# Moving the preparation of the first feed-forward slot (transpose, rounding and remainder of its rows through PSUM bank 6) to an earlier trip of the attention loop

A Trainium2 kernel in raw Bass, reviewed for correctness before it was run.

## The reference

~~~python
import numpy as np
import jax
import jax.numpy as jnp
def _softmax(x, axis=-1):
    return jax.nn.softmax(x, axis=axis)
def _gelu(x):
    return jax.nn.gelu(x, approximate=True)
def _silu(x):
    return jax.nn.silu(x)
def _sigmoid(x):
    return jax.nn.sigmoid(x)
def _layernorm(x, axis=-1, eps=1e-05):
    m = jnp.mean(x, axis=axis, keepdims=True)
    v = jnp.var(x, axis=axis, keepdims=True)
    return (x - m) / jnp.sqrt(v + eps)
def _scatter_add(tgt, idx, src, axis=0):
    return tgt.at[idx].add(src)
def _segment_sum(src, seg, n):
    return jax.ops.segment_sum(src, seg, n)
kernel_name = 'mk_seq_preln_d1_jaxref_r4_bfeaa9'
def setup_inputs(seed: int=0):
    np.random.seed(seed)
    _w = jnp.asarray
    def _L0_attn_setup():
        import jax, jax.numpy as jnp
        import numpy as np
        from jax import lax
        DIM = 256
        B, N = (4, 1024)
        def _rmsnorm(x, gamma):
            scale = jnp.asarray(x.shape[-1], x.dtype) ** 0.5
            norm = jnp.sqrt(jnp.sum(x * x, axis=-1, keepdims=True))
            return x / jnp.maximum(norm, 1e-12) * scale * gamma
        key = jax.random.key(seed)
        k1, k2 = jax.random.split(key)
        x = jax.random.normal(k1, (B, N, DIM), dtype=jnp.float32)
        w_qkva = jax.random.normal(k2, (3 * DIM, DIM), dtype=jnp.float32) * DIM ** (-0.5)
        gamma = jnp.ones((DIM,), dtype=jnp.float32)
        return {'x': x, 'w_qkva': w_qkva, 'gamma': gamma}
    _L0_attn_in = _L0_attn_setup()
    def _L0_ffn_setup():
        import jax, jax.numpy as jnp
        import numpy as np
        D_MODEL = 256
        HIDDEN = 1024
        NUM_ROUTED = 7
        TOP_K = 2
        def _swiglu(x_flat, wg, wu, wd):
            g = jnp.einsum('nd,edh->enh', x_flat, wg)
            u = jnp.einsum('nd,edh->enh', x_flat, wu)
            h = jax.nn.silu(g) * u
            return jnp.einsum('enh,ehd->end', h, wd)
        key = jax.random.key(seed)
        ks = jax.random.split(key, 8)
        s = 0.02
        return {'x': jax.random.normal(ks[0], (4, 512, D_MODEL), jnp.float32), 'router_w': jax.random.normal(ks[1], (NUM_ROUTED, D_MODEL), jnp.float32) * s, 'w_gate': jax.random.normal(ks[2], (NUM_ROUTED, D_MODEL, HIDDEN), jnp.float32) * s, 'w_up': jax.random.normal(ks[3], (NUM_ROUTED, D_MODEL, HIDDEN), jnp.float32) * s, 'w_down': jax.random.normal(ks[4], (NUM_ROUTED, HIDDEN, D_MODEL), jnp.float32) * s, 'sw_gate': jax.random.normal(ks[5], (1, D_MODEL, HIDDEN), jnp.float32) * s, 'sw_up': jax.random.normal(ks[6], (1, D_MODEL, HIDDEN), jnp.float32) * s, 'sw_down': jax.random.normal(ks[7], (1, HIDDEN, D_MODEL), jnp.float32) * s}
    _L0_ffn_in = _L0_ffn_setup()
    _d = {'L0_attn_x': _L0_attn_in['x'], 'L0_attn_w_qkva': _L0_attn_in['w_qkva'], 'L0_attn_gamma': _L0_attn_in['gamma'], 'L0_ffn_router_w': _L0_ffn_in['router_w'], 'L0_ffn_w_gate': _L0_ffn_in['w_gate'], 'L0_ffn_w_up': _L0_ffn_in['w_up'], 'L0_ffn_w_down': _L0_ffn_in['w_down'], 'L0_ffn_sw_gate': _L0_ffn_in['sw_gate'], 'L0_ffn_sw_up': _L0_ffn_in['sw_up'], 'L0_ffn_sw_down': _L0_ffn_in['sw_down']}
    _x0 = _d['L0_attn_x']
    _d['L0_attn_x'] = jax.random.normal(jax.random.fold_in(jax.random.key(seed), 1), (4, 1024, 256), dtype=_x0.dtype)
    del _x0
    return _d
def reference(L0_attn_x, L0_attn_w_qkva, L0_attn_gamma, L0_ffn_router_w, L0_ffn_w_gate, L0_ffn_w_up, L0_ffn_w_down, L0_ffn_sw_gate, L0_ffn_sw_up, L0_ffn_sw_down):
    def _L0_attn_ref(x, w_qkva, gamma):
        import jax, jax.numpy as jnp
        import numpy as np
        from jax import lax
        DIM = 256
        B, N = (4, 1024)
        def _rmsnorm(x, gamma):
            scale = jnp.asarray(x.shape[-1], x.dtype) ** 0.5
            norm = jnp.sqrt(jnp.sum(x * x, axis=-1, keepdims=True))
            return x / jnp.maximum(norm, 1e-12) * scale * gamma
        h = _rmsnorm(x, gamma)
        qkva = jnp.einsum('bnd,ed->bne', h, w_qkva)
        q, kv, a = jnp.split(qkva, 3, axis=-1)
        a = jax.nn.sigmoid(a)
        def binary_operator(e_i, e_j):
            a_i, kv_i = e_i
            a_j, kv_j = e_j
            return (a_j * a_i, a_j * kv_i + kv_j)
        _, y = lax.associative_scan(binary_operator, (a, kv), axis=1)
        return q * y
    def _L0_ffn_ref(x, router_w, w_gate, w_up, w_down, sw_gate, sw_up, sw_down):
        import jax, jax.numpy as jnp
        import numpy as np
        D_MODEL = 256
        HIDDEN = 1024
        NUM_ROUTED = 7
        TOP_K = 2
        def _swiglu(x_flat, wg, wu, wd):
            g = jnp.einsum('nd,edh->enh', x_flat, wg)
            u = jnp.einsum('nd,edh->enh', x_flat, wu)
            h = jax.nn.silu(g) * u
            return jnp.einsum('enh,ehd->end', h, wd)
        orig_shape = x.shape
        x_flat = x.reshape(-1, orig_shape[-1])
        N = x_flat.shape[0]
        logits = x_flat @ router_w.T
        top_vals, top_idx = jax.lax.top_k(logits, TOP_K)
        top_w = jax.nn.softmax(top_vals, axis=-1)
        combine = jnp.sum(jax.nn.one_hot(top_idx, NUM_ROUTED, dtype=x.dtype) * top_w[..., None], axis=1)
        routed_out = _swiglu(x_flat, w_gate, w_up, w_down)
        mixed = jnp.einsum('end,ne->nd', routed_out, combine)
        shared_out = _swiglu(x_flat, sw_gate, sw_up, sw_down)
        mixed = mixed + jnp.mean(shared_out, axis=0)
        return mixed.reshape(orig_shape)
    x = L0_attn_x
    x = x + _L0_attn_ref(_layernorm(x, axis=-1), L0_attn_w_qkva, L0_attn_gamma)
    x = x + _L0_ffn_ref(_layernorm(x, axis=-1), L0_ffn_router_w, L0_ffn_w_gate, L0_ffn_w_up, L0_ffn_w_down, L0_ffn_sw_gate, L0_ffn_sw_up, L0_ffn_sw_down)
    return x
_drawn_inputs = setup_inputs
def setup_inputs(seed=0):
    import zlib
    import numpy as np
    out = dict(_drawn_inputs(seed))
    spreads = {'L0_attn_gamma': (1.0, 0.2)}
    factors = {'L0_ffn_router_w': 4.691,
     'L0_ffn_w_gate': 3.991,
     'L0_ffn_w_up': 3.944,
     'L0_ffn_w_down': 3.948,
     'L0_ffn_sw_gate': 2.85,
     'L0_ffn_sw_up': 2.817,
     'L0_ffn_sw_down': 2.818}
    for name, (base, spread) in spreads.items():
        noise = np.random.default_rng([zlib.crc32(name.encode()), seed]).standard_normal(out[name].shape)
        drawn = base * np.exp(spread * noise) if base else spread * noise
        out[name] = jnp.asarray(drawn.astype(out[name].dtype))
    for name, factor in factors.items():
        out[name] = (out[name] * factor).astype(out[name].dtype)
    return out
~~~

## The kernel before

This version passed the check below.

Parts that the change does not touch are left out, as marked.

~~~python
from contextlib import ExitStack
import concourse.bass as bass
from concourse import mybir
F32 = mybir.dt.float32
F32R = mybir.dt.float32r
F16 = mybir.dt.float16
I32 = mybir.dt.int32
ALU = mybir.AluOpType
ACT = mybir.ActivationFunctionType
AX_X = mybir.AxisListType.X
P = 128
SLOT = 256
EPS = 1e-5
TINY2 = 1e-24
FLOOR = EPS * TINY2 / 256
LOWEST = -3.0e38
def preln_scan_moe_kernel(nc, x, w_qkva, gamma, router_w, w_gate, w_up, w_down,
                          sw_gate, sw_up, sw_down, out):
    B, S, D = x.shape
    E, _, H = w_gate.shape
    N = B * S
    TILES = N // P
    CH = 512
    CT = CH // P
    NC = N // CH
    KD = D // P
    JH = H // P
    EP = 8
    TOP = 2
    ST = SLOT // P
    SHARED = N // SLOT
    SBN = 4
    SA = SHARED - SBN
    BLOCKS = (TOP * N + E * (P - 1)) // P
    NS = E - 1
    ROUTED = (BLOCKS - NS + 1) // 2
    QUAD = 2 * SLOT
    QUADS = 12
    PAIRED = ROUTED - 2 * QUADS
    TURNS = QUADS + PAIRED
    AT_PAIRS, FULL = QUADS * QUAD, ROUTED * SLOT
    THR = N // P
    COLS = NS + ROUTED * ST
    R0 = SA + NS
    LONES = list(range(SA, R0))
    assert SA == 12 and R0 % 2 == 0 and NS % 2 == 0 and TURNS % 2 == 0
    assert PAIRED == 8 and E <= PAIRED and COLS >= BLOCKS
    GT = 8
    T0 = SA * ST
    BATCH = 4
    BATCHES = T0 // BATCH
    OWN = TOP * ST
    OWN_TILES = (4, 4, 4, 5, 7, 8)
    MIXED = [TOP * OWN_TILES[b] + BATCH * (b + 1) for b in range(BATCHES)]
    assert OWN_TILES[-1] == SBN * ST
    assert BATCHES == 6 and SBN == 4
    CHUNKS = TOP * TILES // GT
    PAIRS = JH // 2
    WPART = KD * H
# ... lines 60 to 62 left out
    z_dram = nc.dram_tensor("z_rows", [N, D], F32).ap()
    sorted_dram = nc.dram_tensor("sorted_rows", [COLS * P, D], F32).ap()
    y_dram = nc.dram_tensor("expert_rows", [TOP * N + COLS * P, D], F32).ap()
    BK = 32
    NBK = P // BK
    LD = 16 * NBK
# ... lines 69 to 74 left out
    with ExitStack() as ctx:
# ... lines 76 to 137 left out
        GROUPS = TOP * TILES // 16
# ... lines 139 to 176 left out
        DESC, NUMBERS = iota_f[:, 0:EP], iota_f[0:1, EP:EP + TURNS]
        GROUP_AT, VALUES = iota_f[:, 40:40 + GROUPS], iota_f[:, 48:64]
# ... lines 179 to 196 left out
        ps = ctx.enter_context(nc.psum_tensor("ps", [P, 8, 512], F32))
        def sem(name):
            return ctx.enter_context(nc.semaphore(name))
# ... lines 200 to 235 left out
        z_out = [sem(f"z_out{g}") for g in range(NC)]
        z_ld = sem("z_ld")
        zT_psum = sem("zT_psum")
        zT_ready = sem("zT_ready")
        lg_psum = sem("lg_psum")
        lg_ready = sem("lg_ready")
        hot_made = sem("hot_made")
        hot_used = sem("hot_used")
        listed = sem("listed")
        hot = sem("hot")
        pre_psum = sem("pre_psum")
        gap_ready = sem("gap_ready")
        mix_ready = sem("mix_ready")
        routed = sem("routed")
        y_free = sem("y_free")
        gath = [sem("gath0"), sem("gath1")]
        x_put = [sem("x_put0"), sem("x_put1")]
        x_ld = [sem("x_ld0"), sem("x_ld1")]
        xT_psum = sem("xT_psum")
        xhi_ready = sem("xhi_ready")
        x_split = sem("x_split")
        whi_ready = [sem(f"whi_ready{k}") for k in range(3)]
        wlo_ready = [sem(f"wlo_ready{k}") for k in range(3)]
        gu_psum = sem("gu_psum")
        silu_ready = sem("silu_ready")
        gated = sem("gated")
        hhi_ready = sem("hhi_ready")
        h_ready = sem("h_ready")
        down_psum = sem("down_psum")
        down_free = sem("down_free")
        half_added = sem("half_added")
        y_half = sem("y_half")
        y_out = [sem("y_out0"), sem("y_out1")]
        got_in = [sem(f"got_in{b}") for b in range(BATCHES)]
        own_in = [sem(f"own_in{j}") for j in range(SBN)]
        weighed = sem("weighed")
        summed = sem("summed")
        mixed = sem("mixed")
        outs = sem("outs")
        PARTS = (2, 1, 0)
        PART_A = PARTS[0]
        PART_BANKS = (0, 1, 6)
        WARM = (14, 4)
        NB0 = R0 + ROUTED
        def slot_of(i):
            return LONES[i] if i < NS else R0 + i - NS
        def lones_before(n):
            return sum(k < n for k in LONES)
        def blocks_of(i):
            return 1 if i < NS else ST
        def col_of(i):
            return i if i < NS else NS + (i - NS) * ST
        def signals(i):
            return 16 * sum(blocks_of(k) for k in range(i % 2, i + 1, 2))
        def h32_of(par, early):
            return h32_early[:, par, :, :] if early else ps[:, 7, :].rearrange("p (j n) -> p j n", j=2)
        def unit(t, h):
            return t[:, h // 2, :, h % 2 * SLOT:(h % 2 + 1) * SLOT]
        def loads_of(b, r):
            return 16 * (r // 2 + (1 if b else 2))
        block = ctx.enter_context(nc.Block())
        def raw_rows(gate, up, down):
            return (gate.rearrange("(p k) h -> p k h", p=P), up.rearrange("(p k) h -> p k h", p=P),
                    down.rearrange("(j p) d -> p j d", p=P))
        def parts_of(w):
            return [w[:, 0, :].rearrange("p (k h) -> p k h", k=KD),
                    w[:, 1, :].rearrange("p (k h) -> p k h", k=KD),
                    w[:, 2, :].rearrange("p (j d) -> p j d", j=JH)]
        @block.sync
        def _(sp):
            for half in range(2):
                ts = slice(half * CT // 2, (half + 1) * CT // 2)
                sp.dma_start(resid[:, ts, :], x_t[:, ts, :]).then_inc(x_half[half], 16)
            w_v = w_qkva.rearrange("(e p) d -> p e d", p=P)
            for part in PARTS:
                es = slice(part * KD, (part + 1) * KD)
                sp.dma_start(w_nat[:, es, :], w_v[:, es, :]).then_inc(w_in[part], 16)
            for g in range(1, NC):
                sp.dma_start(resid[:, g * CT:(g + 1) * CT, :], x_t[:, g * CT:(g + 1) * CT, :]
                             ).then_inc(x_in[g], 16)
            def load_x(n, slot, dram, par):
                sp.wait_ge(xT_psum, n + 1)
                for a in range(NBK):
# ... lines 319 to 354 left out
            def put_x(i):
                sp.wait_ge(gath[i % 2], signals(i))
                if i < NS:
                    sp.dma_start(sorted_dram[i * P:(i + 1) * P], x_stage[:, i % 2, 0, :]).then_inc(x_put[i % 2], 16)
                else:
                    sp.dma_start(rows_of(sorted_dram, i - NS + NS // ST), x_stage[:, i % 2, :, :]
                                 ).then_inc(x_put[i % 2], 16)
            def load_sorted(i):
# ... lines 363 to 365 left out
                for a in range(NBK):
                    if i < NS:
                        sp.dma_start(x_rows[a * BK:(a + 1) * BK, n % 2, 0:P // BK, :], piece_of(sorted_dram, i, P, a)
                                     ).then_inc(x_ld[n % 2], 16)
                    else:
                        sp.dma_start(x_rows[a * BK:(a + 1) * BK, n % 2, :, :],
                                     piece_of(sorted_dram, i - NS + NS // ST, SLOT, a)).then_inc(x_ld[n % 2], 16)
# ... lines 373 to 429 left out
            for j in range(PAIRED):
                r, n, u = QUADS + j, R0 + 2 * QUADS + j, j % 2
                load_down(r + 1, 1 - u, n, shared_rows if r + 1 == TURNS else None)
                if r + 2 <= TURNS:
                    load_gate_up(r + 2, u, n + 1, shared_rows if r + 2 == TURNS else None)
                v = n + 4 - R0
                if v < ROUTED:
                    put_and_load(v, u, v // 2)
                else:
                    load_x(n + 4, SA + v - ROUTED, z_dram, u)
            def store_tiles(t0, t1):
# ... lines 441 to 481 left out
        def _(pool):
# ... lines 483 to 510 left out
            def scales1(g):
                ts = slice(g * CT, (g + 1) * CT)
                if g < 2:
                    pool.wait_ge(mv1_ready, g + 1)
                else:
                    pool.wait_ge(mv1_taken, g + 1)
                    step(pool.tensor_scalar(var1[:, ts], mv1[:, ts, 1], FLOOR, None, ALU.max))
# ... lines 518 to 605 left out
        def _(act):
            for k, (dst, src) in enumerate((
                    (g_nat[:, :], gamma.rearrange("(k p) -> k p", p=P)),
                    (r_nat[:, :], router_w))):
                act.dma_start(dst, src).then_inc(small_in, 16)
            def h_rows(g):
                act.wait_ge(scaled1, g + 1)
                for t in range(g * CT, (g + 1) * CT):
# ... lines 614 to 618 left out
            def prepare(nth, part):
# ... lines 620 to 622 left out
                for k in range(KD):
                    last = act.activation(wT_32[:, part, k, :], ps[:, PART_BANKS[nth], k * D:(k + 1) * D],
                                          ACT.Identity, scale=gT[:, k:k + 1])
                last.then_inc(wT_scaled, 1)
                act.wait_ge(wT_scaled, nth + 1)
                act.activation(wT_hi[:, part, :, :], wT_32[:, part, :, :], ACT.Copy).then_inc(wT_rounded, 1)
            def x_hi(n, h):
                act.wait_ge(xT_psum, n + 3)
                act.activation(unit(xs_hi, h), ps[:, 6, :].rearrange("p (k n) -> p k n", k=KD),
                               ACT.Copy).then_inc(xhi_ready, 1)
            def z_rows(g):
                act.wait_ge(scaled2, g + 1)
                for t in range(g * CT, (g + 1) * CT):
                    last = act.activation(z_all[:, t, :], resid[:, t, :], ACT.Identity,
                                          scale=scale2[:, t:t + 1], bias=bias2[:, t:t + 1])
                last.then_inc(z_ready, 1)
            def h_hi_part(g):
                act.wait_ge(hT_psum, g + 1)
                if g >= 2:
                    act.wait_ge(q_psum, g - 1)
                bank = 0 if g else 4
                act.activation(hT_hi[:, g % 2, 0, :], ps[:, bank, :], ACT.Copy).then_inc(hT_half, 1)
                act.activation(hT_hi[:, g % 2, 1, :], ps[:, bank + 1, :], ACT.Copy).then_inc(hT_rounded, 1)
            def zT_copy():
                act.wait_ge(zT_psum, 1)
                act.wait_ge(zT_ready, NC - 1)
                act.activation(zT[NC - 1][:, :, :], ps[:, 0:2, :], ACT.Copy).then_inc(zT_ready, 1)
            prepare(0, PARTS[0])
            act.wait_ge(hT_psum, 1)
            act.activation(hT_hi[:, 0, 0, :], ps[:, 4, :], ACT.Copy).then_inc(hT_first_hi, 1)
            act.activation(hT_hi[:, 0, 1, :], ps[:, 5, :], ACT.Copy).then_inc(hT_rounded, 1)
            prepare(1, PARTS[1])
            for g in range(NC):
                act.wait_ge(a_psum, g + 1)
                if g >= 2:
                    act.wait_ge(y_ready, g - 1)
                at = 2 + 2 * (g % 2)
                act.activation(a_sb[:, g % 2, :, :], ps[:, at:at + 2, :], ACT.Sigmoid
                               ).then_inc(a_ready, 1)
                if g == 0:
                    h_rows(1)
                elif g < NC - 2:
                    h_rows(g + 2)
                if g + 1 < NC:
                    h_hi_part(g + 1)
                else:
                    x_hi(0, 0)
                if g == 0:
                    h_rows(2)
                if g >= 1:
                    z_rows(g - 1)
                if 4 <= g < 7:
                    act.wait_ge(raw_in[0][g - 4], 16)
                    act.activation(w_hi[0][:, g - 4, :], w_raw[0][:, g - 4, :], ACT.Copy
                                   ).then_inc(whi_ready[g - 4], 1)
            def round_w(k, buf, loads, half):
                if half == 0:
                    act.wait_ge(raw_in[buf][k], loads)
                cols = slice(half * WPART // 2, (half + 1) * WPART // 2)
                ins = act.activation(w_hi[buf][:, k, cols], w_raw[buf][:, k, cols], ACT.Copy)
                if half:
                    ins.then_inc(whi_ready[k], 1)
            def lone(i, between=()):
                n = slot_of(i)
                for p in range(PAIRS):
                    q = n * PAIRS + p
                    par = p % 2
                    act.wait_ge(gu_psum, q + 1)
                    act.wait_ge(gated, q + 1)
                    act.activation(silu[:, par, :, 0:P], ps[:, 2 * par:2 * par + 2, 0:P], ACT.Silu
                                   ).then_inc(silu_ready, 1)
                    if p == PAIRS - 2 and n + 2 not in LONES:
                        x_hi(n + 2, (n + 2) % 4)
                    if p in between:
                        between[p]()
                act.wait_ge(down_psum, n + 2)
                act.wait_ge(y_free, i + 1)
                act.activation(y_rows[:, i % 2, 0, :], ps[:, 4, 0:D], ACT.Copy).then_inc(down_free, 1)
            def slot(n, h, r=None, nxt=None, turns=(), early=False, between=()):
                for p in range(PAIRS):
                    q = n * PAIRS + p
                    par = p % 2
                    act.wait_ge(gu_psum, q + 1)
                    act.activation(silu[:, par, :, :], ps[:, 2 * par:2 * par + 2, 0:SLOT], ACT.Silu
                                   ).then_inc(silu_ready, 1)
                    if nxt is not None:
                        round_w((0, 0, 1, 1)[p], nxt[0], nxt[1], p % 2)
                    act.wait_ge(gated, q + 3)
# ... lines 711 to 714 left out
                    for at, ahead in turns:
                        if at == p:
                            x_hi(n + ahead, (h + ahead) % 4)
                    if p in between:
                        between[p]()
# ... lines 720 to 726 left out
            def quad(n, h, r=None, nxt=None, turns=((2, 2), (5, 3)), early=False, between=()):
                for j in range(JH):
# ... lines 729 to 740 left out
                    for at, ahead in turns:
                        if at == j:
                            x_hi(n + ahead, (h + ahead) % 4)
                    if j in between:
                        between[j]()
# ... lines 746 to 748 left out
                if r is not None:
# ... lines 750 to 754 left out
                    act.activation(y_rows[:, 1, :, :], ps[:, 6:8, D:2 * D], ACT.Copy).then_inc(y_half, 1)
            slot(0, 0, early=True, turns=((2, 1),), between={1: lambda: z_rows(NC - 1), 2: zT_copy})
            slot(1, 1, early=True, turns=((1, 1), (3, 2)))
            act.wait_ge(gap_ready, 1)
# ... lines 759 to 763 left out
            for i in range(2):
                lone(i)
            lone(2, between={p: lambda p=p: round_w((0, 0, 1, 1)[p], 0, loads_of(0, 0), p % 2) for p in range(4)})
            lone(3, between={p: lambda p=p: round_w(2, 0, loads_of(0, 0), p) for p in range(2)})
            for i in range(4, 6):
                lone(i)
# ... lines 770 to 780 left out
            def weigh(tiles):
                for t in tiles:
                    act.wait_ge(got_in[t // BATCH], 16 * TOP)
                    for k in range(TOP):
                        act.activation(got[:, t, k, :], got[:, t, k, :], ACT.Identity,
                                       scale=mix_w[:, k, t:t + 1]).then_inc(weighed, 1)
            quad(NB0, NB0 % 4, between={j: lambda j=j: weigh((j - 4,)) for j in range(4, JH)})
            weigh(range(4, 13))
            quad(NB0 + 2, (NB0 + 2) % 4, turns=(), between={j: lambda j=j: weigh((13 + j,)) for j in range(JH - 1)})
            weigh(range(20, T0))
        @block.tensor
        def _(pe):
# ... lines 793 to 822 left out
                for kd in range(KD):
                    for k in range(CT):
                        last = pe.transpose(ps[:, bank + kd, k * P:(k + 1) * P],
                                            z_all[:, g * CT + k, kd * P:(kd + 1) * P], ident[:, :])
                last.then_inc(hT_psum, 1)
            def turn_last_z():
                pe.wait_ge(z_ready, NC)
                pe.wait_ge(gated, 5)
                for kd in range(KD):
                    for k in range(CT):
                        z = z_all[:, (NC - 1) * CT + k, :].rearrange("p (i k) -> p k i", k=KD)
                        last = pe.transpose(ps[:, kd, k * P:(k + 1) * P], z[:, kd], ident[:, :])
                last.then_inc(zT_psum, 1)
            def route(g, bank):
                pe.wait_ge(zT_ready, g + 1)
                if g >= 1:
                    pe.wait_ge(lg_ready, g)
                for k in range(CT):
                    for kd in range(KD):
                        last = pe.matmul(ps[:, bank, k * EP:k * EP + E],
                                         zT[g][:, kd, k * P:(k + 1) * P], rT[:, kd, 0:E],
                                         start=kd == 0, stop=kd == KD - 1)
                last.then_inc(lg_psum, 1)
            def project(g, part, bank, signal, between=None):
                c = g % 2
                for e in range(KD):
                    if e and between is not None:
                        between()
                    at = e * P
                    terms = [(w, h, kd) for kd in range(KD)
                             for w, h in ((wT_hi, hT_hi), (wT_hi, hT_lo), (wT_lo, hT_hi))]
                    for i, (w, h, kd) in enumerate(terms):
                        if part == PART_A and e == 0 and i == len(terms) // KD:
                            pe.wait_ge(hT_split, g + 1)
                        last = pe.matmul(ps[:, bank + e, :], w[:, part, kd, at:at + P], h[:, c, kd, :],
                                         start=i == 0, stop=i == len(terms) - 1)
                last.then_inc(signal, 1)
            def turn_back(g, bank):
                pe.wait_ge(o_ready, g + 1)
                if g >= 1:
                    pe.wait_ge(res_ready, g)
                for k in range(CT):
                    for e in range(KD):
                        at = (k % 2) * D + e * P
                        last = pe.transpose(ps[:, bank + k // 2, at:at + P],
                                            y_sb[:, g % 2, e, k * P:(k + 1) * P], ident[:, :])
                last.then_inc(o_psum, 1)
            turn_w(PARTS[0], PART_BANKS[0])
            turn_first()
            turn_w(PARTS[1], PART_BANKS[1])
            turn_w(PARTS[2], PART_BANKS[2])
            for _ in range(WARM[1]):
                pe.transpose(ps[:, 3, 0:P], ident[:, :], ident[:, :])
            for g in range(NC):
                one = 2 + 2 * (g % 2)
                two = 6 - one
                if g == 0:
                    pe.wait_ge(hT_first_lo, 1)
                    pe.wait_ge(wT_split, 1)
                else:
                    pe.wait_ge(hT_lo_half, g)
                    pe.wait_ge(y_ready, g)
                project(g, PART_A, one, a_psum)
                if g >= 1:
                    turn_back(g - 1, 6)
                if g >= 3:
                    route(g - 3, 0)
                if g >= 1:
                    pe.wait_ge(o_ready, g)
                if g == 0:
                    pe.wait_ge(wT_split, 2)
                project(g, 1, two, kv_psum)
                if 1 <= g < NC - 1:
                    turn_h(g + 1)
                pe.wait_ge(a_ready, g + 1)
                if g == 0:
                    pe.wait_ge(wT_split, 3)
                project(g, 0, one, q_psum, between=(lambda: turn_h(1)) if g == 0 else None)
            def last_back():
                turn_back(NC - 1, 4)
            def last_routes(g):
                pe.wait_ge(res_ready, NC - 1)
                route(g, 7)
# ... lines 906 to 919 left out
            def slot(n, h, buf, m=None, between=(), down=None, skip=NS):
                pe.wait_ge(x_split, n - skip + 1)
                if m is not None:
                    for k in range(2):
# ... lines 924 to 944 left out
                if down is None:
                    pe.wait_ge(down_free, n + 1)
                else:
                    pe.wait_ge(res_ready, NC)
                for p in range(PAIRS):
# ... lines 950 to 963 left out
            def quad(n, h, buf, m=None, between=(), skip=NS, ahead=2, wide=True, apart=False):
                pe.wait_ge(x_split, n - skip + 2)
                if m is not None:
                    for k in range(2):
# ... lines 968 to 990 left out
                if ahead:
                    pe.wait_ge(x_split, n - skip + 4)
                for t in range(ST, 2 * ST):
                    for j in range(JH):
# ... lines 995 to 998 left out
                        for i, (a, w) in enumerate(terms):
                            o = ps[:, t + 4, 0:D] if apart else ps[:, 6, (t - ST) * D:(t - ST + 1) * D]
                            last = pe.matmul(o, a[:, j, t * P:(t + 1) * P],
                                             w[:, 2, j * D:(j + 1) * D], start=j == 0 and i == 0,
# ... lines 1003 to 1032 left out
            for k in range(3):
                pe.wait_ge(wlo_ready[k], 1)
            slot(0, 0, 0, between={0: last_back, 2: lambda: last_routes(NC - 3),
                                   6: lambda: last_routes(NC - 2), JH - 1: turn_last_z},
                 down=lambda: last_routes(NC - 1), skip=0)
            slot(1, 1, 0, between={1: ranks}, skip=0)
            for n in range(2, SA, 2):
                at = {4: {6: [0], JH: [1]}, 6: {0: [2], 1: [3], 6: [4], JH: [5]}, 8: {0: [6], 1: [7]}}.get(n, {})
                quad(n, n % 4, 0, skip=0, ahead=2 if n + 2 < SA else 0, wide=False,
                     between={j: lambda cs=cs: [list_part(c) for c in cs] for j, cs in at.items()})
            for i in range(NS):
                lone(i)
# ... lines 1045 to 1054 left out
        def _(dve):
# ... lines 1056 to 1107 left out
            def h_lo_part(g):
                bank = 0 if g else 4
                dve.wait_ge(hT_half, g)
                dve.tensor_tensor(hT_lo[:, g % 2, 0, :], ps[:, bank, :], hT_hi[:, g % 2, 0, :].bitcast(F32),
# ... lines 1112 to 1133 left out
            def take_logits(g, bank):
                dve.wait_ge(lg_psum, g + 1)
                dve.tensor_copy(logits[:, g * CT:(g + 1) * CT, 0:E],
                                ps[:, bank, 0:CT * EP].rearrange("p (k e) -> p k e", e=EP)[:, :, 0:E]
                                ).then_inc(lg_ready, 1)
            def scan(g, between=None):
                c, kv = g % 2, 4 - 2 * (g % 2)
                dve.wait_ge(a_ready, g + 1)
# ... lines 1142 to 1144 left out
                for e in range(KD):
                    if e and between is not None:
                        between()
                    last = dve.tensor_tensor_scan(y_sb[:, c, e, :], a_sb[:, c, e, :], ps[:, kv + e, :],
                                                  state[:, e:e + 1] if c else 0.0, ALU.mult, ALU.add)
                last.then_inc(y_ready, 1)
                dve.wait_ge(y_ready, g + 1)
# ... lines 1152 to 1165 left out
            def turn_lone(h, nth):
                dve.wait_ge(x_ld[h % 2], nth)
                for k in range(KD):
                    last = dve.transpose(unit(xs_lone, h)[:, k, 0:P].rearrange("p (b j) -> p b j", j=BK),
                                         x_rows[:, h % 2, 0:P // BK, :].rearrange("p b (i k) -> p k b i", k=KD)[:, k])
                last.then_inc(xT_psum, 1)
            def x_lo(nth, h):
                dve.wait_ge(xhi_ready, nth)
                dve.tensor_tensor(unit(xs_lo, h), ps[:, 6, :].rearrange("p (k n) -> p k n", k=KD),
                                  unit(xs_hi, h).bitcast(F32), ALU.subtract).then_inc(x_split, 1)
            def prepare_lo(nth, part):
                dve.wait_ge(wT_rounded, nth + 1)
                dve.tensor_tensor(wT_lo[:, part, :, :], wT_32[:, part, :, :],
                                  wT_hi[:, part, :, :].bitcast(F32), ALU.subtract).then_inc(wT_split, 1)
            def prepare(nth, part):
                dve.wait_ge(prep, nth + 2)
                turned = ps[:, PART_BANKS[nth], :].rearrange("p (k n) -> p k n", k=KD)
                step(dve.tensor_tensor(wT_32[:, part, :, :], turned,
                                       gT[:, :].unsqueeze(2).broadcast_to([P, KD, D]), ALU.mult))
                dve.tensor_copy(wT_hi[:, part, :, :], wT_32[:, part, :, :]).then_inc(wT_rounded, 1)
                prepare_lo(nth, part)
            statistics1(0)
            dve.wait_ge(prep, 1)
            dve.tensor_copy(gT[:, :], ps[:, 7, 0:KD])
            dve.tensor_copy(rT[:, :, 0:E], ps[:, 7, KD:KD + KD * E].rearrange("p (k e) -> p k e", k=KD)
                            ).then_inc(prep_done, 1)
            dve.wait_ge(prep_done, 1)
            first_rows()
            prepare_lo(0, PARTS[0])
            first_lo(0, hT_first_hi, hT_first_lo)
            first_lo(1, hT_rounded, hT_split)
            collect1(1)
            settle1(1)
            prepare_lo(1, PARTS[1])
            prepare(2, PARTS[2])
            statistics1(2)
            for g in range(NC):
                if g >= 1:
                    residual(g - 1)
                if g >= 3:
                    take_logits(g - 3, 0)
                if g == NC - 1:
                    turn_x(0, LD)
                scan(g, None if g + 1 < NC else lambda: x_lo(1, 0))
                if g + 1 < NC:
                    h_lo_part(g + 1)
                times_q(g)
                if g >= 2:
                    turn_z(g - 2)
                if g + 3 < NC:
                    statistics1(g + 3)
            residual(NC - 1, 4, stats=False)
            def over_experts(a):
                return a.unsqueeze(2).broadcast_to([P, TILES, EP])
            desc = DESC.unsqueeze(1).broadcast_to([P, TILES, EP])
            def choose(k):
                if k == 0:
                    dve.wait_ge(lg_ready, NC)
                    dve.wait_ge(consts, 5)
                step(dve.tensor_reduce(top[:, k, :], logits[:, :, :], AX_X, ALU.max))
                step(dve.tensor_tensor(tmp[:, :, :], logits[:, :, :], over_experts(top[:, k, :]),
                                       ALU.is_equal))
                step(dve.tensor_tensor(tmp[:, :, :], tmp[:, :, :], desc, ALU.mult))
                step(dve.tensor_reduce(col[:, :], tmp[:, :, :], AX_X, ALU.max))
                step(dve.tensor_tensor(first[:, k, :, :], over_experts(col[:, :]), desc, ALU.is_equal))
                if k == 0:
                    step(dve.scalar_tensor_tensor(out=logits[:, :, :], in0=first[:, 0, :, :],
                                                  scalar=LOWEST, in1=logits[:, :, :],
                                                  op0=ALU.mult, op1=ALU.add))
                else:
                    dve.tensor_tensor(gap[:, :], top[:, 0, :], top[:, 1, :], ALU.subtract
                                      ).then_inc(gap_ready, 1)
                    dve.tensor_tensor(tmp[:, :, :], first[:, 0, :, :], first[:, 1, :, :], ALU.add
                                      ).then_inc(hot, 1)
            def rank_totals():
                dve.wait_ge(pre_psum, 1)
                total = ps[:, 7, TILES * EP:2 * TILES * EP].rearrange("p (t e) -> p e t", e=EP)
                step(dve.tensor_copy(count[:, :, :], total))
                step(dve.tensor_tensor_scan(incl[:, :, :].rearrange("p e t -> p (e t)"),
                                            keep[:, :, :].rearrange("p e t -> p (e t)"),
                                            count[:, :, :].rearrange("p e t -> p (e t)"),
                                            0.0, ALU.mult, ALU.add))
            def rank_blocks():
                step(dve.tensor_scalar(n_blocks[:, :], incl[:, :, TILES - 1], 1.0 / P, None, ALU.mult))
                step(dve.tensor_tensor(cmp[:, :, :], n_blocks[:, :].unsqueeze(2).broadcast_to([P, EP, THR]),
# ... lines 1251 to 1271 left out
            FAR = float(TOP * N * P)
# ... lines 1273 to 1334 left out
            AT_Q, AT_P = NS, NS + QUADS
# ... lines 1336 to 1458 left out
            def gate(n, at, par, early, skip, up):
                q = n * PAIRS + at
                hq = (n - skip) * PAIRS + at
                dve.wait_ge(silu_ready, q + 1)
                dve.wait_ge(h_ready, hq + (1 if early else 2))
                dve.tensor_tensor(h32_of(par, early), up, silu[:, par, :, :], ALU.mult).then_inc(gated, 1)
            def rest(n, at, par, early, skip, out, hi):
# ... lines 1466 to 1468 left out
            def turn(n, h, ahead, nth, skip, kind):
                if kind == "lone":
                    turn_lone((h + ahead) % 4, nth)
                else:
                    dve.wait_ge(x_split, n + ahead - skip)
                    dve.wait_ge(down_free, n + 1)
                    turn_x((h + ahead) % 4, nth)
            def slot(n, h, turns=(), nxt=None, routed=None, shared=None, early=False, between=(), skip=NS):
                for p in range(PAIRS):
# ... lines 1478 to 1484 left out
                    for at, ahead, nth in turns:
                        if p == at + 1:
                            x_lo(n + ahead - skip + 1, (h + ahead) % 4)
                    for at, ahead, nth in turns:
                        if p == at:
# ... lines 1490 to 1500 left out
            def quad(n, h, turns=(), kind="pair", nxt=None, routed=None, shared=None, early=False, between=(), skip=NS,
                     apart=False):
                for j in range(JH):
# ... lines 1504 to 1509 left out
                    for at, ahead, nth in turns:
                        if j == at + 1 and kind == "pair":
                            x_lo(n + ahead - skip + 1, (h + ahead) % 4)
                    for at, ahead, nth in turns:
                        if j == at:
# ... lines 1515 to 1523 left out
                if shared is not None and apart:
                    for t in range(ST):
                        add_last(t, shared * ST + ST + t)
                elif shared is not None:
                    add_narrow(n + 1, shared * ST + ST)
                if routed is not None:
# ... lines 1530 to 1534 left out
            def lone(i, between=()):
                n = slot_of(i)
                for p in range(PAIRS):
# ... lines 1538 to 1544 left out
                    if p == PAIRS - 2 and psum:
                        x_lo(n + 2 - lones_before(n + 2) + 1, (n + 2) % 4)
                    if p == PAIRS - 3:
                        turn(n, n % 4, 2, loads(n + 2), lones_before(n + 2), "pair" if psum else "lone")
                    if p in between:
                        between[p]()
# ... lines 1551 to 1573 left out
            slot(0, 0, turns=((1, 1, loads(1)),), shared=0, early=True, skip=0, between={
                ("gated", 0): lambda: statistics2(NC - 1), 1: logits_and_z,
                2: lambda: take_logits(NC - 2, 7), "down": choices})
            slot(1, 1, turns=((0, 1, loads(2)), (2, 2, loads(3))), shared=1, early=True, skip=0, between={
                0: rank_totals, 1: rank_blocks, 2: rank_quarters, "down": kinds_and_places})
            def ahead_of(n):
                return ((1, 2, loads(n + 2)), (4, 3, loads(n + 3)))
            betweens = {
                2: {0: pair_targets, 3: lone_places, 6: lone_targets, 7: find_pairs, "down": move_all,
                    "half": lambda: first_places(0)},
                4: {0: lambda: hot_rows(0), 3: lambda: hot_cols(0), 6: lambda: hot_rows(1), 7: lambda: hot_cols(1),
                    "down": lambda: (first_places(1), lists(2)), "half": lambda: lists(3)},
                6: {0: lambda: hot_rows(4), 3: lambda: hot_cols(4), 6: lambda: hot_rows(5), 7: lambda: hot_cols(5),
                    "down": lambda: lists(6), "half": lambda: lists(7)},
                8: {3: sum_lists, 6: take_lists, 7: take_targets, "down": owners}, 10: {}}
            for n in range(2, SA, 2):
                quad(n, n % 4, turns=ahead_of(n), kind="pair" if n + 2 < SA else "lone", shared=n,
                     early=n + 2 < SA, skip=0, between=betweens[n])
            for i in range(3):
                lone(i)
            lone(3, between={2: lambda: split_half(1, 0, 0), 3: lambda: split_half(1, 0, 1)})
            for i in range(4, 6):
                lone(i)
# ... lines 1597 to 1619 left out
            quad(NB0, NB0 % 4, turns=ahead_of(NB0), shared=SA, between={
                6: lambda: mix_own(0, (0,)), 7: lambda: mix_own(0, (1,)),
                "down": lambda: (mix_own(1, (0, 1)), mix_weighed(0)), "half": lambda: mix_weighed(1)})
            quad(NB0 + 2, (NB0 + 2) % 4, shared=SA + 2, apart=True, between={
                0: lambda: sum_weighed(2), 1: lambda: add_weighed(2), 2: lambda: mix_own(2, (0,)),
                3: lambda: sum_weighed(3), 4: lambda: add_weighed(3),
                5: lambda: mix_own(2, (1,)), 6: lambda: mix_own(3, (0,)), 7: lambda: sum_weighed(4),
                "down": lambda: (add_weighed(4), mix_own(3, (1,)), mix_weighed(5))})
_INS = ['L0_attn_x', 'L0_attn_w_qkva', 'L0_attn_gamma', 'L0_ffn_router_w', 'L0_ffn_w_gate',
        'L0_ffn_w_up', 'L0_ffn_w_down', 'L0_ffn_sw_gate', 'L0_ffn_sw_up', 'L0_ffn_sw_down']
def kernel(**inputs):
# ... lines 1631 to 1636 left out
    for name in _INS:
        a = _np.ascontiguousarray(inputs[name])
        arrays[f"in_{name}_dram"] = a
        args.append(nc.dram_tensor(f"in_{name}_dram", a.shape, _mybir.dt.from_np(a.dtype), kind="ExternalInput").ap())
    shape = inputs['L0_attn_x'].shape
    args.append(nc.dram_tensor("out_0_dram", shape, _mybir.dt.float32, kind="ExternalOutput").ap())
# ... lines 1643 to 1646 left out
~~~

## The change

The first shared-expert slot needs its 256 rows of z transposed into PSUM bank 6, rounded by ScalarE into `xs_hi`, and its remainder written by VectorE into `xs_lo`. This work sat in the last trip of the attention loop, on the path into the feed-forward phase. The change does it in trip `FIRST_AT = NC - 3`, when VectorE no longer has first-norm statistics to compute. Because bank 6 is needed again by later transposes of the attention output, TensorE's `turn_back` of that trip first waits for the split to be finished.

~~~diff
--- before.py
+++ after.py
@@ -273,8 +273,9 @@
         mixed = sem("mixed")
         outs = sem("outs")
         PARTS = (2, 1, 0)
         PART_A = PARTS[0]
+        FIRST_AT = NC - 3
         PART_BANKS = (0, 1, 6)
         WARM = (14, 4)
         NB0 = R0 + ROUTED
         def slot_of(i):
@@ -660,14 +661,15 @@
                 act.activation(a_sb[:, g % 2, :, :], ps[:, at:at + 2, :], ACT.Sigmoid
                                ).then_inc(a_ready, 1)
                 if g == 0:
                     h_rows(1)
-                elif g < NC - 2:
-                    h_rows(g + 2)
+                else:
+                    if g == FIRST_AT:
+                        x_hi(0, 0)
+                    if g < NC - 2:
+                        h_rows(g + 2)
                 if g + 1 < NC:
                     h_hi_part(g + 1)
-                else:
-                    x_hi(0, 0)
                 if g == 0:
                     h_rows(2)
                 if g >= 1:
                     z_rows(g - 1)
@@ -860,8 +862,10 @@
             def turn_back(g, bank):
                 pe.wait_ge(o_ready, g + 1)
                 if g >= 1:
                     pe.wait_ge(res_ready, g)
+                if g == FIRST_AT:
+                    pe.wait_ge(x_split, 1)
                 for k in range(CT):
                     for e in range(KD):
                         at = (k % 2) * D + e * P
                         last = pe.transpose(ps[:, bank + k // 2, at:at + P],
@@ -1203,11 +1207,11 @@
                 if g >= 1:
                     residual(g - 1)
                 if g >= 3:
                     take_logits(g - 3, 0)
-                if g == NC - 1:
+                if g == FIRST_AT:
                     turn_x(0, LD)
-                scan(g, None if g + 1 < NC else lambda: x_lo(1, 0))
+                scan(g, None if g != FIRST_AT else lambda: x_lo(1, 0))
                 if g + 1 < NC:
                     h_lo_part(g + 1)
                 times_q(g)
                 if g >= 2:
~~~

## The check

The check is the build for the chip, then a run in the instruction-level simulator with its race detector on. The run must end, and the outputs must be finite and agree with the reference within bounds. The ways it can end:

A. it passes
B. a data race: two accesses to the same memory (SBUF, PSUM or DRAM) that nothing orders, a PSUM bank conflict among them
C. a semaphore race: a wait that different increments can meet, or an increment or clear that is not ordered with a wait and can change what the wait sees
D. deadlock or hang: instructions wait on each other for ever, whether the build finds the cycle, the simulator stops, or the run times out
E. NaN or inf turns up in an output or on the way
F. wrong values: finite, but they differ from the reference by more than the check allows
G. a read of memory that was never written or still holds another tile's data, or an access out of bounds
H. the build refuses the kernel: no space, an operand or instruction that the hardware rules do not allow, or a check of the builder such as low-precision accumulation
I. the chip stops the program with an error

## The review, before the run

The numbers are NC = 8 and FIRST_AT = 5. Three calls move from g = 7 to g = 5: `turn_x(0, LD)`, `x_hi(0, 0)` and `x_lo(1, 0)`.

**PSUM bank 6, before the transpose.** In trip 5 TensorE runs `turn_back(4, 6)`, which writes banks 6 and 7. VectorE runs `residual(4)`, which consumes them, then `take_logits(2, 0)`, then `turn_x(0, LD)`. The old code had the same order with `residual(6)`. TensorE then works in bank 0 (`route`), the kv pair, banks 0 and 1 (`turn_h(6)`) and the q pair, none of which is bank 6.

**Bank 6, after the transpose.** This is the new hazard, because `turn_back(5, 6)` and `turn_back(6, 6)` now follow. The Trainium skill's PSUM page says two engines in one bank and quadrant at the same time collide, even at different columns.
- `turn_back` is called in trip 6 with its argument g = 5, so `if g == FIRST_AT: pe.wait_ge(x_split, 1)` fires on the right call.
- ScalarE's read signals `xhi_ready`; `x_lo` waits for it, reads bank 6 and signals `x_split`; TensorE waits for that. Both readers are covered.
- `turn_back(6, 6)` follows in TensorE order and also waits for `res_ready` 6.

**Bank 6 in slot 0.** `turn_x(1)` now follows `residual(6)` instead of `x_lo(1, 0)`. `residual(6)` sits earlier on VectorE and consumes the output of `turn_back(6)`. `last_back` uses banks 4 and 5. Safe.

**Deadlock among the compute engines.**
- ScalarE in trip 5 issues the sigmoid (`a_ready` 6) before `x_hi` waits for `xT_psum` 3.
- VectorE reaches `turn_x` after `o_psum` 5 and `lg_psum` 3. TensorE supplies both in trip 5 without needing anything ScalarE issues after that sigmoid.
- `x_lo` waits for `xhi_ready` 1, and ScalarE needs only `turn_x` for that.
- In trip 6 `project` already waits for `y_ready` 6. Scan 5 raises that after `x_lo` in VectorE order, so the new wait adds no cycle.

**Counts.** `turn_x(0)`, `x_hi(0, 0)` and `x_lo(1, 0)` still run once each. `xT_psum` 3, `xhi_ready` 1 and `x_split` 1 keep their meaning, and slot 0 on TensorE still waits for `x_split` 1. `load_x(2)` waits for `xT_psum` 3 and merely becomes eligible earlier. `x_ld[0]` cannot pass 64 before `turn_x(0)` has finished.

**ScalarE branches.** `h_rows(g + 2)` still runs for g = 1 to 5, and `h_hi_part` for g + 1 < NC. Trip 7 loses only `x_hi`.

**Source rows.** In natural order slot 0 is the first 256 tokens, inside z chunk 0. `z_rows(0)` runs in ScalarE trip 1, four trips ahead of the new use.

**Numerics.** The values and arithmetic are the same; only the time moves.

**Least trust: the SP queue and the SBUF layout, both in omitted lines.** `x_hi` in trip 5 now precedes `z_rows(4)`, so SP must issue `load_x(0)` before any wait for `z_ready` 5. The old placement required only that it come before `z_ready` 7. A load placed behind the store of chunk 4 or 5 would hang. Nothing slot 0 needs forces such a late place, since only chunk 0 must have been stored. The two early `xT_psum` increments implied by `n + 1` and `n + 3` must also exist by trip 5.

The second doubt is whether half 0 of `xs_hi` or `xs_lo` shares bytes with something live until trips 5 to 7. One `zT` chunk has the shape of such a half, so an overlap would fit. `hT`, `wT`, `a_sb` and `y_sb` were all in use at the old time too, at least in part, so they likely do not overlap. Only a buffer that dies between trips 5 and 7 could break. No visible line shows one.

Chances: A 71%, B 10%, C 2%, D 11%, E 1%, F 2%, G 2%, H 1%, I 0%.

Forecast: A

## The result

The version failed with a data race.

~~~text
PsumBankConflict: PSUM bank conflict (core 0): PE WRITE(ps) and the earlier DVE READ(ps) both use PSUM bank 0, partitions 0-31, and nothing orders them: the earlier instruction is DVE instruction #202 and engine PE is only synchronized with DVE instructions through #192. Two engines may not access one 2048-byte PSUM bank within the same 32-partition quadrant at the same time, reads included and whether or not their bytes overlap (here partitions 0-127 on DVE and 0-127 on PE): the bank is one single-ported RAM per partition and the hardware does not arbitrate. On trn2 the NEFF runs to completion and NRT reports TRAINIUM_NC_ERROR_TYPE_PSUM_COLLISION (NRT_EXEC_COMPLETED_WITH_ERR, code 1004), a colliding read can return corrupted data and a colliding Activation or DVE write is mostly dropped; measured for every pairing of a PE write, an Activation read or write and a DVE read or write in one block, clean across quadrants and across banks. Order the two with a semaphore wait, or put them on different banks. (neuron-cc's scheduler fences such pairs, in a pass concourse does not run; Tile serializes the accesses to each PSUM bank.)
Prior Instruction I-7090 : DVE TensorCopy wait:S[lg_psum]>=5 out=[dt.float32@logits_139_set+128:[[256, 128], [8, 4], [1, 7]]] in=[dt.float32@ps_set:[[4096, 128], [8, 4], [1, 7]]]  update:S[lg_ready]++1
Current Instruction I-3517 :  PE Matmult wait:S[gated]>=1 out=[dt.float32@ps_set:[[4096, 128], [1, 256]]] in=[dt.float32r@xs_hi_54_set:[[2048, 128], [1, 256]], dt.float32r@w_both0_50_set:[[12288, 128], [1, 128]]] start_tensor_calc=True stop_tensor_calc=False tile_size=(128, 128) tile_position=(0, 0) 
~~~

## The repair

A later version passed the same check. Against the failing version:

~~~diff
--- before.py
+++ after.py
@@ -1030,18 +1030,19 @@
                 pe.wait_ge(down_free, n + 1)
                 for p in range(PAIRS):
                     pe.wait_ge(gated, n * PAIRS + p + 3)
                     for j in (2 * p, 2 * p + 1):
                         last = pe.matmul(ps[:, 4, 0:D], h_lone[:, j, 0:P], w[:, 2, j * D:(j + 1) * D],
                                          start=j == 0, stop=j == JH - 1)
                 last.then_inc(down_psum, 1)
             for k in range(3):
                 pe.wait_ge(wlo_ready[k], 1)
+            pe.wait_ge(lg_ready, NC - 3)
             slot(0, 0, 0, between={0: last_back, 2: lambda: last_routes(NC - 3),
                                    6: lambda: last_routes(NC - 2), JH - 1: turn_last_z},
                  down=lambda: last_routes(NC - 1), skip=0)
             slot(1, 1, 0, between={1: ranks}, skip=0)
             for n in range(2, SA, 2):
                 at = {4: {6: [0], JH: [1]}, 6: {0: [2], 1: [3], 6: [4], JH: [5]}, 8: {0: [6], 1: [7]}}.get(n, {})
                 quad(n, n % 4, 0, skip=0, ahead=2 if n + 2 < SA else 0, wide=False,
                      between={j: lambda cs=cs: [list_part(c) for c in cs] for j, cs in at.items()})
             for i in range(NS):
~~~

## Why

The failing read is `take_logits(4, 0)`. The tool prints its wait as `wait:S[lg_psum]>=5`, and `take_logits` waits for `g + 1`. VectorE calls it in trip 7 through `take_logits(g - 3, 0)`, and it reads bank 0.

The failing write is the first matmul of `slot(0, 0, 0)`. It reads `xs_hi` and `w_both0`, both printed without an offset, and writes 256 columns at the start of `ps`, which is bank 0. ScalarE's `ps[:, 2 * par:2 * par + 2, 0:SLOT]` confirms that pair 0 lives in banks 0 and 1.

Its wait, `S[gated]>=1`, does not help. ScalarE waits `q + 3` for the gate of pair q, so `gated` appears to start with two increments made in advance. `gated>=1` for pair 0 is then one of those. The line that raises it is left out, and the message shows it does not reach instruction #202.

Before the change the order came from `x_split`. VectorE's trip 7 ran `residual(6)`, `take_logits(4, 0)`, `turn_x(0, LD)`, then `scan(7)` with `x_lo(1, 0)` inside. `x_lo` raised `x_split` to 1. TensorE's slot 0 opens with `pe.wait_ge(x_split, n - skip + 1)`, which is 1. That wait therefore also meant that `take_logits(4, 0)` was over.

The change moved `x_lo(1, 0)` to trip 5. `x_split` now reaches 1 two trips before `take_logits(4, 0)`. The wait still protects `xs_lo`, but says nothing about bank 0.

No other visible wait takes its place. In trip 7 TensorE waits for `y_ready` 7 and `o_ready` 7, for `res_ready` 6 in `turn_back(6, 6)`, and for `lg_ready` 4 and `zT_ready` 5 in `route(4, 0)`. It also waits for `hT_lo_half` 7 and `hT_split` 8, which appear to come from `h_lo_part(7)` in trip 6, and before slot 0 for `wlo_ready` 1, whose raising lines are left out; the message shows that none of them reaches #202. The `y_ready`, `res_ready` and `lg_ready` values come from VectorE's trip 6 or earlier. `o_ready` 7 and `zT_ready` 5 belong to the work of trip 6. `a_ready` 8 comes from ScalarE, which in trip 7 had waited only for `a_psum` 8 and `y_ready` 6 at that point.

The next waits that would cover the read stand inside slot 0, among them `o_ready` 8 in `last_back` at position 0, if `times_q(7)` raises it as it appears to, and `lg_ready` 5 in `route(5, 7)` through `last_routes(NC - 3)` at position 2. For the first matmul of pair 0 both come too late, as the tool shows: TensorE is synchronized through #192, and the read is #202. Which instruction #192 is cannot be counted from the lines shown.

The repair is one line, `pe.wait_ge(lg_ready, NC - 3)`, before `slot(0, ...)`. NC - 3 is 5, and `take_logits(4, 0)` raises `lg_ready` to 5 by its own `.then_inc(lg_ready, 1)`. It cures the race, because the copy out of bank 0 has finished before slot 0 writes there. It cannot hang on its own account: the copy needs `lg_psum` 5 from `route(4, 0)`, which precedes the wait on TensorE. That 5 is the number of logit copies made inside the loop; it equals `FIRST_AT` only by coincidence.

The changed ScalarE branches and the new `pe.wait_ge(x_split, 1)` in `turn_back` have nothing to do with bank 0. The latter guards bank 6, and the repair leaves it alone. Moving the three calls back to trip 7 and taking out the new wait restores the earlier order, which passed. With the wait left in `turn_back(5, 6)`, TensorE would by the code wait in trip 6 for an `x_split` that VectorE raises only in trip 7 (not run).

## On a chip

Yes, if the two overlap: the Trainium skill's PSUM page says such a pair raises `PSUM_COLLISION` with status 1004 and that colliding reads mostly get wrong data, and a matmul that comes first would overwrite logits not yet copied. By the code TensorE still has two projections of 12 matmuls each between `route(4, 0)` and slot 0, so VectorE may often finish in time, but nothing enforces it. No run on a chip is shown.

## The review in hindsight

The step that went wrong is under counts: "`xT_psum` 3, `xhi_ready` 1 and `x_split` 1 keep their meaning, and slot 0 on TensorE still waits for `x_split` 1." The number was kept, but its meaning was not. It was assumed that the wait served only `xs_lo` and bank 6. The VectorE work that had stood before `x_lo(1, 0)` in trip 7 was mentioned for bank 6 ("The old code had the same order with `residual(6)`"), but not as work that `x_split` 1 had covered.

Visible code was enough to raise the suspicion. In trip 7 `take_logits(g - 3, 0)` stands before the old `turn_x` and `x_lo`, and reads bank 0. ScalarE's `silu` read puts pair 0 of slot 0 in banks 0 and 1. TensorE's first visible wait on the copy's own count is `lg_ready` 5 in `route(5, 7)`, which comes at position 2 of the slot, and `last_back` with its wait for `o_ready` 8 is already inside the slot. Asking what now frees bank 0 for slot 0 leads to this place; what raises `gated` in advance, what raises `wlo_ready`, and the waits in the slot's left-out lines, are hidden.

The review followed the bank that the moved work uses, bank 6, and was right about it. It did not follow the banks of the instructions that wait on the moved signal. Its list for slot 0 covers `turn_x(1)` and banks 4 and 5, but not banks 0 to 3. It placed the least trust in the SP queue and the SBUF layout, where the check found nothing.

## What to carry to other kernels

When an instruction that raises a semaphore moves earlier, its waiters lose, through that semaphore, the order with the work of that engine that now comes after it. List the instructions between the new place and the old one, and for each find another wait that covers it. Check the PSUM banks of the waiting code, not only those of the moved code: a consumer can owe a free bank to a signal named after something else. An unchanged count does not show that a wait still covers the same work.
